# A change to a kernel

A Trainium2 kernel in raw Bass. Each change is traced through the code before it is run; then its result is given, and at the end why.

## The inputs

From the reference program:

~~~python
kernel_name = 'mk_adaln_ffn_d2_seqx_r8_230b3b'
~~~

The reference program's inputs, by name, type and shape:

~~~text
x: float32 [8, 256, 128]
itok_B_0_2: int32 [8]
itok_B_0_8: int32 [8]
L0_cond_W1: float32 [128, 32]
L0_cond_b1: float32 [32]
L0_cond_v: float32 [32]
L0_ffn_gate_weight: float32 [8, 128]
L0_ffn_w1: float32 [8, 512, 128]
L0_ffn_b1: float32 [8, 512]
L0_ffn_w2: float32 [8, 128, 512]
L0_ffn_b2: float32 [8, 128]
L1_cond_W1: float32 [10, 128, 32]
L1_cond_b1: float32 [10, 32]
L1_cond_W2: float32 [10, 32, 128]
L1_cond_b2: float32 [10, 128]
L1_cond_gamma: float32 [10, 128]
L1_cond_beta: float32 [10, 128]
L1_ffn_gate_w: float32 [128, 8]
L1_ffn_w1: float32 [8, 128, 512]
L1_ffn_b1: float32 [8, 512]
L1_ffn_w2: float32 [8, 512, 128]
L1_ffn_b2: float32 [8, 128]
L1_ffn_gamma: float32 [128]
L1_ffn_beta: float32 [128]
~~~

## The kernel

This version passes the check below. Parts that the changes do not touch are left out, as marked.

~~~python
import numpy as np
import concourse.bass as bass
from concourse import mybir
from contextlib import ExitStack
F32 = mybir.dt.float32
F32R = mybir.dt.float32r
BF16 = mybir.dt.bfloat16
F16 = mybir.dt.float16
I32 = mybir.dt.int32
U32 = mybir.dt.uint32
ACT = mybir.ActivationFunctionType
ALU = mybir.AluOpType
AX = mybir.AxisListType
B, S, D, E, H, A = 8, 256, 128, 8, 512, 32
N = B * S
NT = N // 128
NG = 4
# ... lines 18 to 21 left out
NB = 2
BB = NT // NB
TPB = BB * 2 + E - 1
CAP = BB * 128
NSX = E * CAP + (E - 1) * 128
NSY = 2 * CAP + NSX
ROW = 2 * D + 2
EB16 = 2048 + 256
# ... lines 30 to 36 stand in the diff
NYO = 16
LOADS = 8
def l0_steps():
    out = [(e, [0, 1]) for e in range(E)]
# ... lines 41 to 46 left out
SLOW = 1.25
MID = {
    "x1T": 0.0, "x1c": 0.3, "h": 1.9, "hr": 2.9, "ad": 4.6, "xa": 5.6, "st1": 6.4, "rs1": 7.9, "n1": 8.0,
    "x2": 9.3, "st2": 10.6, "rs2": 12.1, "n2": 12.2, "xn": 13.6, "hi": 14.6, "nT": 15.3, "nTc": 15.6, "lo": 15.7,
# ... lines 51 to 59 stand in the diff
    NTL = NB * TPB
    UNITS, upos, uwid = [], [], []
    p = 0.0
    for s, (e, gs) in enumerate(STEPS):
# ... lines 64 to 81 left out
        first_slot, before, held, ptr = [], [], [None] * n, 0
# ... lines 83 to 115 left out
    with ExitStack() as ctx:
        def sb(name, shape, dt=F32):
            return ctx.enter_context(nc.sbuf_tensor(name, shape, dt))
        def sem(name):
            return ctx.enter_context(nc.semaphore(name))
        scx = [nc.dram_tensor(f"sorted_in{i}", [NSX, ROW // 2], F32, kind="Internal").ap() for i in range(NB)]
        scy = [nc.dram_tensor(f"sorted_out{i}", [NSY, D], F32, kind="Internal").ap() for i in range(NB)]
        acc = sb("acc", [128, NT, D + 1])
        first = sb("first", [128, 2 * N + 8 * 2 * S])
        xT = first[:, 0:N]
# ... lines 126 to 135 stand in the diff
        identb = sb("identb", [128, 128], BF16)
        identh = sb("identh", [128, 128], F16)
        onesb = sb("onesb", [128, 128], BF16)
        mg = sb("mg", [128, B * 257])
# ... lines 140 to 162 left out
        gw0 = sb("gw0", [D, E])
        gw1 = sb("gw1", [D, E])
        L32 = sb("L32", [128, NT * E])
        L2 = sb("L2", [128, NT * E])
# ... lines 167 to 179 stand in the diff
        xh = sb("xh", [128, N], F16)
        xl = sb("xl", [128, N], F16)
# ... lines 182 to 187 stand in the diff
        cb1 = sb("cb1", [A, B])
        cw2 = sb("cw2", [A + 1, B, D])
        fgb = sb("fgb", [128, 2, D])
        hTs = sb("hTs", [A + 1, 512])
# ... lines 192 to 214 left out
        OB = sb("OB", [128, BB, E], BF16)
# ... lines 216 to 234 left out
        ld = {}
        def load_sem(name):
            ld[name] = sem("ld_" + name)
            return ld[name]
# ... lines 239 to 245 left out
        s_w0h = sem("s_w0h")
        s_w0 = sem("s_w0")
        s_w16h = sem("s_w16h")
        s_w16 = sem("s_w16")
        s_bxh = sem("s_bxh")
        s_bx = sem("s_bx")
        s_raw = [sem(f"s_raw{i}") for i in range(2)]
        s_out = sem("s_out")
        t_rk = sem("t_rk")
        t_ix = sem("t_ix")
        t_te = sem("t_te")
        t_pad = sem("t_pad")
        t_ext = [sem(f"t_ext{k}") for k in range(2)]
        t_sc = [[[sem(f"t_sc{b}{k}{z}") for z in range(2)] for k in range(2)] for b in range(NB)]
        t_xr = [sem(f"t_xr{i}") for i in range(NX)]
        t_tr = sem("t_tr")
        t_xt = sem("t_xt")
        t_xe = sem("t_xe")
        t_yo = sem("t_yo")
        t_so = [sem(f"t_so{i}") for i in range(NYO)]
        t_yg = [sem(f"t_yg{i}") for i in range(NB * 4)]
# ... lines 267 to 271 left out
        p_col = sem("p_col")
# ... lines 273 to 281 left out
        p_lc = sem("p_lc")
        p_one = sem("p_one")
        b_cnt = sem("b_cnt")
        b_sum = sem("b_sum")
        b_upd = sem("b_upd")
# ... lines 287 to 315 left out
        def link(eng, who, ins):
            c = chain[who]
            c[1] += 1
            ins.then_inc(c[0], 1)
            eng.wait_ge(c[0], c[1])
        Q = {k: [] for k in ("pe", "act", "dve", "pool", "sp")}
        def at(q, pos, fn):
            Q[q].append((pos, len(Q[q]), fn))
        def spread(q, who, pos, step, parts):
            reached = {}
            for n, part in enumerate(parts):
                def fn(eng, n=n, part=part):
                    if n:
                        eng.wait_ge(chain[who][0], reached["n"])
                    ins = part(eng)
                    if n < len(parts) - 1:
                        chain[who][1] += 1
                        reached["n"] = chain[who][1]
                        ins.then_inc(chain[who][0], 1)
                at(q, pos + step * n, fn)
        def mid_pos(name, g):
            return M0[g] + MID[name] / UNIT_US * (SLOW if g < 2 else 1.0)
# ... lines 338 to 344 stand in the diff
                continue
            if x in KEPT_RES:
                pos = PG + 1.5 + KEPT * KEPT_RES.index(x)
# ... lines 348 to 368 left out
        done1 = {g: last_term(g, ("y", "b2", "x2", "moe")) for g in range(NG)}
        misc = []
        for b in range(B):
            misc.append((PB[b], ("po", b), (p_no, b + 1)))
# ... lines 373 to 379 stand in the diff
            misc.append((mid_pos("x1T", g), ("x1T", g), (m_x1, g + 1)))
            misc.append((mid_pos("h", g), ("h", g), (m_hs, 2 * g + 2)))
            misc.append((mid_pos("ad", g), ("ad", g), (m_xa, g + 1)))
            misc.append((mid_pos("nT", g), ("nT", g), (m_nTc, g + 1)))
            misc.append((mid_pos("lg", g), ("lg", g), (m_d, g + 1)))
            misc.append((mid_pos("rk", g), ("rk", g), (t_te, g // 2 + 1) if g % 2 else (t_ix, g + 1)))
# ... lines 386 to 392 stand in the diff
            mb[key] = (6 + i, held[i][1])
            held[i] = (pos + HOLD.get(key[0], 0.8), free)
        mpos = {key: pos for pos, key, _ in misc}
        def misc_bank(eng, key):
            i, free = mb[key]
            if free is not None:
                eng.wait_ge(free[0], free[1])
# ... lines 400 to 418 left out
        def pe_m1(u):
# ... lines 420 to 425 left out
            def tile(pe):
                if v == 0:
                    pe.wait_ge(s_w16, E)
                    pe.wait_ge(s_bx, 1)
                    pe.wait_ge(ld["kb"], 16)
# ... lines 431 to 443 left out
            def dense(pe):
                e, gs = STEPS[v]
                if c == 0:
                    pe.wait_ge(s_w0, e + 1)
# ... lines 448 to 460 left out
        def result_read(eng, x):
            kind, v, q = x
            if kind == "tile":
                eng.wait_ge(t_yo, v + 1)
            elif x in KEPT_RES:
                eng.wait_ge(s_ysv, KEPT_RES.index(x) + 1)
            else:
                eng.wait_ge(s_acc, where[("y", x)] + 1)
# ... lines 469 to 503 left out
        def act_gelu(u):
            kind, v, c = UNITS[u]
            def fn(act):
# ... lines 507 to 512 stand in the diff
                    act.activation(dst, src, ACT.Gelu, scale=1.0 / (WS * XS)).then_inc(s_g, 1)
                    return
                e, gs = STEPS[v]
                act.activation(dst, src, ACT.Gelu_apprx_tanh, bias=b1f[:, e * 4 + c:e * 4 + c + 1],
                               scale=1.0 / (WS0 * XS0)).then_inc(s_g, 1)
            return fn
        def h16_free(eng, u):
# ... lines 520 to 525 stand in the diff
                h16_free(act, u)
                act.activation(wide(h16, h16_at[u], u), wide(h32, h32_at[u], u), ACT.Copy, scale=HS).then_inc(s_hi, 1)
            return fn
        def lo_part(u):
            def fn(dve):
                dve.wait_ge(s_hi, u + 1)
                h16_free(dve, u)
                dve.scalar_tensor_tensor(wide(l16, h16_at[u], u), wide(h32, h32_at[u], u), HS, wide(h16, h16_at[u], u),
                                         ALU.mult, ALU.subtract).then_inc(s_lo, 1)
# ... lines 535 to 542 left out
        def keep(n):
            x = KEPT_RES[n]
            def fn(act):
                if n == 0:
                    act.wait_ge(p_po, B)
                act.wait_ge(s_m2, m2_count[(last_unit[x[:2]], x[2])])
                act.activation(ysv[:, n, :], bank[4 + res_of[x] % 2], ACT.Copy).then_inc(s_ysv, 1)
# ... lines 550 to 554 left out
        def before(dve, i):
# ... lines 556 to 559 left out
            else:
                dve.wait_ge(ld["xtm"], 16)
        def gated(i, x):
            def fn(dve):
# ... lines 564 to 566 left out
                dve.wait_ge(b_upd, 17)
                if x in KEPT_RES:
                    n = KEPT_RES.index(x)
                    dve.wait_ge(s_ysv, n + 1)
                    src = ysv[:, n, :]
                else:
                    dve.wait_ge(s_m2, m2_count[(last_unit[x[:2]], q)])
                    src = bank[4 + res_of[x] % 2]
# ... lines 575 to 582 left out
        def add_b2(i, g):
            def fn(dve):
                before(dve, i)
                dve.wait_ge(b_b2, g + 1)
                o = bank[mb[("b2", g)][0]].rearrange("p (t d) -> p t d", t=4)
                dve.tensor_tensor(group_acc(g), group_acc(g), o, ALU.add).then_inc(s_acc, 1)
            return fn
        def add_x2(i, g):
            def fn(dve):
                before(dve, i)
                dve.wait_ge(m_x2, g + 1)
                dve.tensor_tensor(group_acc(g), group_acc(g), x2[:, :, :], ALU.add).then_inc(s_acc, 1)
            return fn
        def add_moe(i, v):
            g, k = v
            def fn(dve):
                before(dve, i)
                dve.wait_ge(t_yg[2 * g + k], 16)
                for j in range(4):
                    z = 4 * (g % 2) + j
                    last = dve.scalar_tensor_tensor(acc_of(4 * g + j), yg[:, g // 2, k, z, :], wk[:, g // 2, k, z:z + 1],
                                                    acc_of(4 * g + j), ALU.mult, ALU.add)
                last.then_inc(s_acc, 1)
            return fn
        for i, (pos, kind, v) in enumerate(terms):
# ... lines 608 to 644 stand in the diff
        def w16_high(k):
            def fn(act):
                act.wait_ge(s_raw[k % 2], 16 * (k // 2 + 1))
                act.activation(w16_part(k, 0), raw_of(k), ACT.Copy, scale=WS).then_inc(s_w16h, 1)
# ... lines 649 to 668 stand in the diff
        def bias_high(act):
            act.wait_ge(ld["bx"], 16)
            act.activation(bx, braw, ACT.Copy, scale=KBS).then_inc(s_bxh, 1)
        def bias_low(dve):
            dve.wait_ge(s_bxh, 1)
            dve.wait_ge(ld["kb"], 32)
            link(dve, "dve", dve.tensor_scalar(bx, bx, lom[:, :], None, ALU.mult))
            dve.scalar_tensor_tensor(bx, braw, KBS, bx, ALU.mult, ALU.subtract).then_inc(s_bx, 1)
# ... lines 677 to 703 stand in the diff
            act.dma_start(ident[:, :], t["ident"]).then_inc(ld["ident"], 16)
# ... lines 705 to 712 stand in the diff
            sp.dma_start(gw1[:, :], t["gw1"]).then_inc(load_sem("gw1"), 16)
            sp.dma_start(fgb[:, :, :].rearrange("p k d -> p (k d)"), t["fgb"].to_broadcast([128, 2 * D])).then_inc(load_sem("fgb"), 16)
            sp.dma_start(iota8[:, :, :], t["iota8"]).then_inc(load_sem("iota8"), 16)
            s0 = load_sem("kb")
            sp.dma_start(kb[:, :], t["kb"]).then_inc(s0, 16)
            sp.dma_start(lom[:, :], t["lom"]).then_inc(s0, 16)
            s0 = load_sem("sort")
            sp.dma_start(triu[:, :], t["triu"]).then_inc(s0, 16)
            sp.dma_start(it128[:, :], t["it128"]).then_inc(s0, 16)
            sp.dma_start(region[:, :], t["region"]).then_inc(s0, 16)
            sp.dma_start(tokid[:, :, :], t["tokid"]).then_inc(s0, 16)
            sp.dma_start(identh[:, :], t["identh"]).then_inc(load_sem("identh"), 16)
            s0 = load_sem("lang")
            sp.wait_ge(p_no, B)
            for b in range(B):
                r = sp.value_load(lid[0:1, b:b + 1], min_val=0, max_val=LANGS - 1)
                sp.dma_start(cw1[:, b, :], t["cw1"][bass.ds(r, 1), :, :].rearrange("a p c -> p (a c)")).then_inc(s0, 16)
                sp.dma_start(cb1[:, b:b + 1], t["cb1"][bass.ds(r, 1), :].rearrange("a p -> p a")).then_inc(s0, 16)
                sp.dma_start(cw2[:, b, :], t["cw2"][bass.ds(r, 1), :, :].rearrange("a p c -> p (a c)")).then_inc(s0, 16)
                sp.dma_start(gbc[:, b, :], t["gbc"][bass.ds(r, 1), :].to_broadcast([128, 2 * D])).then_inc(s0, 16)
        NPAD = 8
        PR = NSX // NPAD
        def pad(b, n):
            def fn(sp):
                sp.dma_start(scx[b][n * PR:n * PR + PR, :], t["pad"][n * PR:n * PR + PR, :]).then_inc(t_pad, 16)
            return fn
        at("sp", 14, sp_later)
        for b in range(NB):
            for n in range(NPAD):
                at("sp", (26 if b == 0 else 100) + 2.4 * n, pad(b, n))
        EB = [0, 1, 2, 3, 4, 5, 4, 5]
        def warm(pe, n):
            for _ in range(n):
                pe.matmul(bank[7][:, 0:128], onesb[:, :], onesb[:, :], start=True, stop=True)
        def pe_prologue(pe):
            pe.wait_ge(p_one, 1)
            warm(pe, WARM[0])
            pe.wait_ge(ld["c0"], 48)
            for g in range(NG):
                pe.wait_ge(ld[f"x{g}"], 16)
# ... lines 753 to 759 left out
            pe.wait_ge(ld["ident"], 16)
# ... lines 761 to 764 left out
        def exponent(b):
            def fn(pe):
                if b == 0:
                    warm(pe, WARM[1])
                    pe.wait_ge(p_m, 1)
                    pe.wait_ge(ld["identb"], 16)
                pe.wait_ge(ld[f"mask{b}"], 16)
                if b == 5:
                    pe.wait_ge(p_col, 1)
# ... lines 774 to 781 left out
        def pooled(b):
            def fn(pe):
                o = misc_bank(pe, ("po", b))
                if b == 0:
                    pe.wait_ge(ld["xtm"], 16)
                    pe.wait_ge(p_one, 2)
                pe.wait_ge(p_ex, 2 * b + 2)
                for j in range(2):
                    for l in range(2):
                        last = pe.matmul(o[:, j * 256:j * 256 + D + 1], ETa[:, b, l * S + j * 128:l * S + j * 128 + 128],
                                         acc[:, 2 * b + l, :], start=(l == 0), stop=(l == 1))
                last.then_inc(p_po, 1)
            return fn
        def trans(b):
            def fn(pe):
                o = misc_bank(pe, ("pt", b))
                pe.wait_ge(p_no, b + 1)
                for j in range(2):
                    last = pe.transpose(o[:, j * 128:j * 128 + 128], ptm[:, b % 2, j * 128:j * 128 + 128], ident[:, :])
                last.then_inc(p_tr, 1)
            return fn
        def logit(b):
            def fn(pe):
                o = misc_bank(pe, ("pl", b))
                if b == 0:
                    pe.wait_ge(ld["gw0"], 16)
                pe.wait_ge(p_ev, b + 1)
                for j in range(2):
                    last = pe.matmul(o[:, j * E:j * E + E], pT[:, b % 2, j * 128:j * 128 + 128], gw0[:, :],
                                     start=True, stop=True)
                last.then_inc(p_lg, 1)
            return fn
        def evac(b):
            def fn(act):
                act.wait_ge(p_tr, b + 1)
                if b >= 2:
                    act.wait_ge(p_lg, b - 1)
                    act.wait_ge(p_x, b - 1)
                act.activation(pT[:, b % 2, :], bank[mb[("pt", b)][0]][:, 0:256], ACT.Copy).then_inc(p_ev, 1)
            return fn
        def norm(b):
            def fn(dve):
                def ln(ins):
                    link(dve, "dve", ins)
                pb = bank[mb[("po", b)][0]]
                dve.wait_ge(p_po, b + 1)
                if b >= 2:
                    dve.wait_ge(p_tr, b - 1)
                ln(dve.tensor_tensor(rr[:, b % 2, 0, :], pb[:, D:512:256], maskt[:, b, 512:514], ALU.mult))
                ln(dve.reciprocal(rr[:, b % 2, 1, :], rr[:, b % 2, 0, :]))
                for j in range(2):
                    last = dve.tensor_scalar(ptm[:, b % 2, j * 128:j * 128 + 128], pb[:, j * 256:j * 256 + D],
                                             rr[:, b % 2, 1, j:j + 1], None, ALU.mult)
                last.then_inc(p_no, 1)
            return fn
        def xsplit(b):
            def fn(dve):
                dve.wait_ge(p_ev, b + 1)
                o_h = xh[:, b * S:b * S + S]
                o_l = xl[:, b * S:b * S + S]
                link(dve, "dve", dve.tensor_scalar(o_h, pT[:, b % 2, :], XS0, None, ALU.mult))
                dve.scalar_tensor_tensor(o_l, pT[:, b % 2, :], XS0, o_h, ALU.mult, ALU.subtract).then_inc(p_x, 1)
            return fn
        def logcopy(b):
            def fn(dve):
                dve.wait_ge(p_lg, b + 1)
                dve.tensor_copy(L32[:, 2 * b * E:2 * b * E + 2 * E], bank[mb[("pl", b)][0]][:, 0:2 * E]).then_inc(p_lc, 1)
# ... lines 849 to 859 left out
        def act_prologue(act):
            act.wait_ge(p_one, 1)
            act.activation(junk[0:1, 0, 0:1], onesb[0:1, 0:1], ACT.Tanh)
            act.wait_ge(ld["c0"], 48)
# ... lines 864 to 872 stand in the diff
                                   bias=scol[:, l * B + i:l * B + i + 1], scale=-1.0).then_inc(p_ex, 1)
                if i == B - 1:
                    act.wait_ge(ld["b1f0"], 16)
# ... lines 876 to 880 left out
        def dve_prologue(dve):
            def ln(ins):
                link(dve, "dve", ins)
            dve.memset(onesb[:, :], 1.0).then_inc(p_one, 1)
# ... lines 885 to 887 left out
            dve.wait_ge(ld["c0"], 48)
# ... lines 889 to 891 left out
            dve.wait_ge(ld["ty"], 16)
            dve.tensor_scalar(is_t[:, 0:1], ty[:, :], 0.0, None, ALU.is_equal)
            ln(dve.tensor_scalar(is_t[:, 1:2], ty[:, :], 1.0, None, ALU.is_equal))
            ln(dve.tensor_tensor(is_t[:, 3:4], is_t[:, 0:1], is_t[:, 1:2], ALU.add))
# ... lines 896 to 901 stand in the diff
            ln(dve.tensor_tensor_scan(pre[:, 1:S + 1], rows[:, :], rows[:, :], -BIG, ALU.max, ALU.max))
            ln(dve.tensor_tensor_scan(suf[:, S:0:-1], rows[:, ::-1], rows[:, ::-1], -BIG, ALU.max, ALU.max))
            dve.wait_ge(p_sc, 2)
            dve.tensor_copy(scol[:, :], bank[5][:, 0:NT]).then_inc(p_col, 1)
            ln(dve.tensor_tensor(cl[:, :], pre[:, 0:S], suf[:, 2:S + 2], ALU.max))
            ln(dve.tensor_scalar(cl[:, :], cl[:, :], is_t[:, 2:3], None, ALU.mult))
            ln(dve.scalar_tensor_tensor(cl[:, :], pre[:, 1:S + 1], is_t[:, 0:1], cl[:, :], ALU.mult, ALU.add))
            ln(dve.scalar_tensor_tensor(mrow, suf[:, 1:S + 1], is_t[:, 1:2], cl[:, :], ALU.mult, ALU.add))
            mr2 = mrow.unsqueeze(1).to_broadcast([B, 2, S])
# ... lines 911 to 932 stand in the diff
            def fn(pe):
                o = misc_bank(pe, ("bis", r))
# ... lines 935 to 942 stand in the diff
                def ln(ins):
                    link(dve, "dve", ins)
                o = bank[mb[("bis", r)][0]]
                dve.wait_ge(b_sum, r + 1)
                if r == 0:
# ... lines 948 to 977 stand in the diff
            pe.transpose(o[:, 0:128], G0[:, :], ident[:, :]).then_inc(b_gt, 1)
        def gates0_ev(act):
            act.wait_ge(b_gt, 1)
            act.activation(gT0[:, :], bank[mb[("gT0", 0)][0]][:, 0:128], ACT.Copy).then_inc(b_ev, 1)
        at("pe", PG + 3.0, gates0_T)
        at("act", PG + 3.0, gates0_ev)
        def b2_mm(g):
            def fn(pe):
                o = misc_bank(pe, ("b2", g))
                if g == 0:
                    pe.wait_ge(ld["b2d"], 16)
                    pe.wait_ge(b_ev, 1)
                r0 = 64 * (g // 2)
                pe.matmul(o[:, :], gT0[r0:r0 + 64, :], b2d[r0:r0 + 64, 512 * (g % 2):512 * (g % 2) + 512], start=True, stop=True)\
                    .then_inc(b_b2, 1)
# ... lines 993 to 995 left out
        def mid(g):
            bt, z = g // 2, g % 2
# ... lines 998 to 1006 left out
            def act_x1(act):
# ... lines 1008 to 1010 left out
                act.activation(x1T[:, :], bank[mb[("x1T", g)][0]], ACT.Copy).then_inc(m_x1, 1)
            def pe_h(pe):
                o = misc_bank(pe, ("h", g))
                if g == 0:
                    pe.wait_ge(ld["lang"], 16 * 4 * B)
# ... lines 1016 to 1019 left out
            def act_h(act):
                o = bank[mb[("h", g)][0]]
                act.wait_ge(m_h, g + 1)
                if g == 0:
                    act.wait_ge(ld["lang"], 16 * 4 * B)
# ... lines 1025 to 1038 left out
            def dve_xa(dve):
# ... lines 1040 to 1044 left out
                dve.tensor_tensor(xa[:, :, :], group_acc(g), o, ALU.add).then_inc(m_xa, 1)
# ... lines 1046 to 1067 left out
                def fn(pool):
                    pool.wait_ge(ready, g + 1)
                    link(pool, "pool", pool.tensor_scalar(rs[:, k, :], mv[:, k, :, 1], EPS, None, ALU.add))
                    pool.tensor_tensor(rs[:, k, :], rs[:, k, :], mhalf[:, :], ALU.pow).then_inc(done, 1)
# ... lines 1072 to 1133 left out
            def pe_lg(pe):
                o = misc_bank(pe, ("lg", g))
                if g == 0:
                    pe.wait_ge(ld["gw1"], 16)
# ... lines 1138 to 1145 left out
            def _(dve):
                dve.wait_ge(m_lg, g + 1)
                ins = dve.tensor_copy(lg[:, :, :], bank[mb[("lg", g)][0]][:, 0:4 * E].rearrange("p (t e) -> p t e", t=4))
                ins.then_inc(m_d, 1)
# ... lines 1150 to 1165 left out
            def _(dve):
                if g == 0:
                    dve.wait_ge(ld["iota8"], 16)
# ... lines 1169 to 1179 left out
            for i in range(4 * z, 4 * z + 4):
                @part
                def _(dve, i=i):
                    ins = dve.tensor_tensor(cumb[:, i + 1, :], cumb[:, i, :], OB[:, i, :], ALU.add)
                    if i == 4 * z + 3:
                        ins.then_inc(m_ob, 1)
                    return ins
            def act_th(act):
                act.wait_ge(m_dl, g + 1)
                act.activation(th[:, :], dl[:, :], ACT.Tanh, scale=0.5).then_inc(m_th, 1)
            def dve_wk(dve):
# ... lines 1191 to 1193 left out
                dve.tensor_scalar(wk[:, bt, 1, bl], th[:, :], s, s, ALU.mult, ALU.add).then_inc(m_wk, 1)
            def ext(k):
                def fn(dve):
                    if g == 0:
                        dve.wait_ge(ld["sort"], 64)
                    if k:
                        dve.wait_ge(t_sc[bt][0][z], 16 * 4)
                    else:
                        rows_free(dve)
                    dve.tensor_copy(xsu[:, bl, D:D + 1], tokid[:, k, bl].unsqueeze(2)).then_inc(t_ext[k], 1)
                return fn
            def pe_rank(pe):
                o = misc_bank(pe, ("rk", g))
                if g == 0:
                    pe.wait_ge(ld["sort"], 64)
# ... lines 1209 to 1225 left out
            def whole(dve):
                dve.tensor_copy(idx[:, bt, :, bl], pk[:, :, bl]).then_inc(t_ix, 1)
            def scatter(k, i):
                def fn(pool):
                    if i == 0:
                        pool.wait_ge(t_ext[k], g + 1)
                        if k == 0:
                            pool.wait_ge(t_ix, g + 1)
                            pool.wait_ge(m_lo, g + 1)
                            if z == 0:
                                pool.wait_ge(t_pad, 16 * NPAD * (bt + 1))
                    j = 4 * z + i
                    pool.indirect_dma_start(scx[bt], bass.IndirectOffsetOnAxis(idx[:, bt, k, j:j + 1], 0), xsf[:, j, :], None)\
                        .then_inc(t_sc[bt][k][z], 16)
                return fn
            at("pe", mpos[("x1T", g)], pe_x1T)
            at("act", pos("x1c"), act_x1)
            at("pe", mpos[("h", g)], pe_h)
# ... lines 1244 to 1271 left out
        def tile_table(b):
# ... lines 1273 to 1280 left out
                return dve.tensor_scalar(ci[:, :], bank[mb[("rk", g)][0]][:, 4 * E:5 * E], 127.0, None, ALU.add)
# ... lines 1282 to 1303 left out
            def _(dve):
                dve.tensor_scalar(tei[:, b, 0, :], tef[:, 0, :], float(E - 1), float(EB16), ALU.min, ALU.mult)
                dve.tensor_tensor(tei[:, b, 1, :], tef[:, 1, :], it128[:, :], ALU.add).then_inc(t_te, 1)
# ... lines 1307 to 1310 left out
        def tile(i):
# ... lines 1312 to 1314 left out
            def sp_in(sp):
# ... lines 1316 to 1324 left out
                sp.dma_start(xrf[:, i % NX, :], scx[b][bass.ds(r, 128), :]).then_inc(t_xr[i % NX], 16)
            def pe_t(pe):
                o = misc_bank(pe, ("t", i)).bitcast(F16)
                if i == 0:
                    pe.wait_ge(ld["identh"], 16)
# ... lines 1330 to 1333 left out
            def turned(eng):
                if i == 0 or i == TPB:
                    eng.wait_ge(s_bx, 1)
# ... lines 1337 to 1340 left out
            def act_x(act):
                src = turned(act)
                act.activation(xt[:, i % NX, :], src, ACT.Copy).then_inc(t_xt, 1)
            def dve_x(dve):
                src = turned(dve)
# ... lines 1346 to 1349 left out
            def dve_y(dve):
                if i >= NYO:
                    dve.wait_ge(t_so[i % NYO], 16 * (i // NYO))
# ... lines 1353 to 1355 left out
                dve.tensor_tensor(y, y, o[:, 0:D], ALU.add).then_inc(t_yo, 1)
            def pool_out(pool):
                pool.wait_ge(t_yo, i + 1)
                pool.wait_ge(t_xe, i + 1)
                pool.indirect_dma_start(scy[b], bass.IndirectOffsetOnAxis(xe[:, i, 0:1], 0), yo[:, i % NYO, :], None)\
                    .then_inc(t_so[i % NYO], 16)
# ... lines 1362 to 1372 left out
        def result_load(g, k):
            b, z = g // 2, g % 2
            def fn(sp):
                if z == 0 and k == 0:
                    for s in range(NYO):
                        sp.wait_ge(t_so[s], 16 * len([i for i in range(TPB * (b + 1)) if i % NYO == s]))
                    sp.wait_ge(s_m2, m2_count[M2[-1]] - NTL)
                r0 = k * CAP + z * 512
                sp.dma_start(yg[:, b, k, 4 * z:4 * z + 4, :], scy[b][r0:r0 + 512, :].rearrange("(t p) d -> p t d", p=128))\
                    .then_inc(t_yg[2 * g + k], 16)
            return fn
        def store(g):
            def fn(sp):
                sp.wait_ge(s_acc, done1[g])
                sp.dma_start(out[g * 512:g * 512 + 512, :].rearrange("(t p) d -> p t d", p=128), group_acc(g)).then_inc(s_out, 16)
# ... lines 1388 to 1397 left out
        def finish(sp):
            sp.wait_ge(s_out, 16 * NG)
# ... lines 1400 to 1423 left out
def constants():
# ... lines 1425 to 1438 left out
    pad = np.zeros((NSX, ROW // 2), np.uint32)
    pad[:, D] = 2 * CAP + np.arange(NSX)
    pad = pad.view(np.float32)
    kb = np.zeros((10, 640), np.float16)
# ... lines 1443 to 1458 stand in the diff
        "region": np.broadcast_to(CAP * np.arange(E, dtype=np.float32), (128, E)).copy(),
        "it128": np.broadcast_to(128 * np.arange(TPB, dtype=np.float32), (128, TPB)).copy(),
        "tokid": (np.arange(128)[:, None, None] + 128 * np.arange(2 * BB).reshape(1, 2, BB)).astype(np.uint32),
        "pad": pad,
# ... lines 1463 to 1517 left out
~~~

## The check

Each version is built for the chip and then run in the instruction-level simulator with its race detector on. The run must end, and the outputs must be finite and agree with the reference within bounds. A version can fail by a data race, a semaphore race, a deadlock, NaN or inf, wrong values, a read of memory that it has not written, or a refusal by the build. The simulator fills memory that was never written with NaN and refuses most reads of bytes that still belong to an earlier tile. The race detector takes semaphore waits and drains, with what follows from them, as order. Queue order serves between TensorE's matmuls and transposes, except in the row-tile case below; on another engine it does not order a compute instruction's write after an earlier compute instruction's read, whatever the distance. It also counts as data races, when nothing orders them, two engines on one PSUM bank and 32-partition quadrant, reads included; two matmuls from different row tiles of one tiling mode into one bank and quadrant; and two Pool instructions in which different Q7 cores both read or both write the same 16 partitions, the cores being counted from each operand's start partition. A wait on an engine's compute instruction covers its earlier compute instructions. Most reads of SBUF or PSUM bytes last written under another tensor's name are refused, padding included.

## Change 1, to the kernel above

~~~diff
--- before.py
+++ after.py
@@ -30,7 +30,7 @@
 WS, XS, HS = 64.0, 16.0, 8.0
 WS0, XS0 = 64.0, 64.0
 KBS = 32.0
-ND = 12
+ND = 14
 NH32 = 6
 NH16 = 8
 NX = 4
@@ -51,9 +51,10 @@
     "lg": 17.0, "acc": 14.0, "top": 18.0, "tanh": 19.3, "wk": 20.9, "rk": 21.2, "rkd": 21.5, "sc": 22.8, "ext1": 27.0,
 }
 KEPT = 1.5
-W0POS = [-36.05, -34.05, -33.05, -30.6, 3.4, 6.4, 9.4, 12.4]
-W0SP = [-60.0, -59.0, -50.0, -49.0, -48.0, -47.0, -46.0, -45.0, -44.0, -43.0]
-P16, W16 = 46.0, 3.7
+W0HI = [-99.0, -98.0, -97.0, -96.0, -95.0, -38.2, -36.2, -34.4]
+W0LO = [-99.6, -98.5, -98.4, -98.3, -98.2, -98.1, -33.5, -32.0]
+RP, BP, BU = 2.3, 1.1, 1.4
+P16, W16 = 6.0, 6.0
 WARM = [52, 50]
 def build_adaln_ffn(nc, t, out):
     STEPS = l0_steps()
@@ -126,10 +127,10 @@
         attn = first[0:A, N:2 * N]
         ETa = first[:, 2 * N:2 * N + 8 * 2 * S].rearrange("p (k s) -> p k s", k=8)
         ysv = first[:, 0:ND * 512].rearrange("p (s n) -> p s n", n=512)
-        late = first[:, ND * 512:2 * N + 8 * 2 * S]
-        yo = late[:, 0:NYO * D].rearrange("p (k d) -> p k d", d=D)
         w0 = sb("w0", [128, E * 2048], F16)
-        yg = w0[:, :].bitcast(F32)[:, 0:NB * 2 * BB * D].rearrange("p (b k t d) -> p b k t d", b=NB, k=2, d=D)
+        w0f = w0[:, :].bitcast(F32)
+        yg = w0f[:, 0:NB * 2 * BB * D].rearrange("p (b k t d) -> p b k t d", b=NB, k=2, d=D)
+        yo = w0f[:, 6144:6144 + NYO * D].rearrange("p (k d) -> p k d", d=D)
         w16 = sb("w16", [128, E * EB16], F16)
         wraw = sb("wraw", [128, 2, 1024])
         ident = sb("ident", [128, 128])
@@ -167,13 +168,12 @@
         junk = sb("junk", [128, 3, NT * E], BF16)
         G0 = sb("G0", [128, NT * E])
         G = sb("G", [128, NT * E])
-        cnt3 = sb("cnt3", [128, 2, 4], BF16)
+        cnt3 = sb("cnt3", [128, 2], BF16)
         bis = sb("bis", [128, 8])
         bisj = sb("bisj", [128, 4])
         inc_i = sb("inc_i", [128, 1], I32)
-        cur_i = sb("cur_i", [128, 2], I32)
-        cand = sb("cand", [128, 4], I32)
-        bitc = sb("bitc", [128, 16 * 3], I32)
+        bitc = sb("bitc", [128, 16 * 3 + 1], I32)
+        bitp = sb("bitp", [128, 16 * 3])
         gT0 = sb("gT0", [128, 128])
         b2d = sb("b2d", [128, 8 * D])
         b1f = sb("b1f", [128, 4 * E])
@@ -182,6 +182,10 @@
         h32 = sb("h32", [128, NH32, 512])
         h16 = sb("h16", [128, NH16, 512], F16)
         l16 = sb("l16", [128, NH16, 512], F16)
+        h16f, l16f = (x[:, :, :].rearrange("p k n -> p (k n)").bitcast(F32) for x in (h16, l16))
+        raw0 = [wraw[:, 0, :], wraw[:, 1, :]] \
+            + [h32[:, 2 * k:2 * k + 2, :].rearrange("p k n -> p (k n)") for k in range(3)] \
+            + [h16f[:, 0:1024], h16f[:, 1024:2048], l16f[:, 0:1024]]
         kb = sb("kb", [10, 512 + 128], F16)
         lom = sb("lom", [10, 1])
         cw1 = sb("cw1", [D, B, A])
@@ -338,7 +342,7 @@
         PB = [-34.5, -32.8, -31.1, -29.4] + [-2.35 + 1.5 * b for b in range(B - 4)]
         PD = [0.1, 2.0, 2.1, 2.2, 4.0, 4.1]
         B0 = PB[B - 1] + PD[5] + 0.3
-        PG = B0 + 39.45
+        PG = B0 + RP * 16 + BU + 1.2
         terms = []
         for x in RES:
             if x[0] != "dense":
@@ -373,7 +377,7 @@
             misc.append((PB[b] + PD[1], ("pt", b), (p_ev, b + 1)))
             misc.append((PB[b] + PD[4], ("pl", b), (p_lc, b + 1)))
         for r in range(17):
-            misc.append((B0 + 3.2 + 2 * r, ("bis", r), (b_upd, r + 1)))
+            misc.append((B0 + RP * r + BP, ("bis", r), (b_upd, r + 1)))
         misc.append((PG, ("gT0", 0), (b_ev, 1)))
         for g in range(NG):
             misc.append((b2_pos[g], ("b2", g), (s_acc, where[("b2", g)] + 1)))
@@ -386,7 +390,7 @@
         for i in range(NTL):
             misc.append((tpos(i) - 2.2, ("t", i), (t_xt, i + 1)))
         misc.sort(key=lambda x: x[0])
-        HOLD = {"bis": 1.8, "rk": 2.0, "ad": 2.0, "h": 1.4}
+        HOLD = {"bis": 1.2, "rk": 2.0, "ad": 2.0, "h": 1.4}
         mb, held = {}, [(-1e9, None), (-1e9 + 1, None)]
         for pos, key, free in misc:
             i = 0 if held[0][0] <= held[1][0] else 1
@@ -507,6 +511,8 @@
                 act.wait_ge(s_m1, u + 1)
                 if h32_before[u] is not None:
                     act.wait_ge(s_lo, h32_before[u] + 1)
+                else:
+                    act.wait_ge(s_w0, E)
                 src = psA[:, m1_bank[u] * 512:(m1_bank[u] + uwid[u]) * 512]
                 dst = wide(h32, h32_at[u], u)
                 if kind == "tile":
@@ -520,6 +526,9 @@
             if h16_before[u] is not None:
                 w = h16_before[u]
                 eng.wait_ge(s_m2, m2_count[(w, parts_of[w][-1])])
+            else:
+                eng.wait_ge(s_w0h, E)
+                eng.wait_ge(s_w0, E)
         def hi_part(u):
             def fn(act):
                 act.wait_ge(s_g, u + 1)
@@ -608,37 +617,36 @@
             make = {"y": gated, "b2": add_b2, "x2": add_x2, "moe": add_moe}[kind]
             at("dve", pos, make(i, v))
         ORDER16 = [0, 1, 2, 3, 4, 5, 6, 7]
-        NL = E
-        def w_pos(k):
-            return W0POS[k] if k < NL else P16 + W16 * (k - NL)
-        def raw_read(eng, k):
-            if k < NL:
-                eng.wait_ge(s_w0, k + 1)
-            else:
-                eng.wait_ge(s_w16, k - NL + 1)
-        def load_w(k):
+        def load_w0(k):
             def fn(sp):
-                if k >= 2:
-                    raw_read(sp, k - 2)
-                if k < NL:
-                    src = t["w_0"][:, k, :]
-                else:
-                    src = t["w_1"][:, ORDER16[k - NL], :]
-                sp.dma_start(wraw[:, k % 2, :], src).then_inc(s_raw[k % 2], 16)
+                sp.dma_start(raw0[k], t["w_0"][:, k, :]).then_inc(load_sem(f"w{k}"), 16)
             return fn
         def w0_high(k):
             def fn(act):
-                act.wait_ge(s_raw[k % 2], 16 * (k // 2 + 1))
-                act.activation(w0[:, k * 2048:k * 2048 + 1024], wraw[:, k % 2, :], ACT.Copy, scale=WS0).then_inc(s_w0h, 1)
+                act.wait_ge(ld[f"w{k}"], 16)
+                act.activation(w0[:, k * 2048:k * 2048 + 1024], raw0[k], ACT.Copy, scale=WS0).then_inc(s_w0h, 1)
             return fn
         def w0_low(k):
             def fn(dve):
                 dve.wait_ge(s_w0h, k + 1)
-                dve.scalar_tensor_tensor(w0[:, k * 2048 + 1024:k * 2048 + 2048], wraw[:, k % 2, :], WS0,
+                dve.scalar_tensor_tensor(w0[:, k * 2048 + 1024:k * 2048 + 2048], raw0[k], WS0,
                                          w0[:, k * 2048:k * 2048 + 1024], ALU.mult, ALU.subtract).then_inc(s_w0, 1)
             return fn
+        for k in range(E):
+            at("act", W0HI[k], w0_high(k))
+            at("dve", W0LO[k], w0_low(k))
+        def w_pos(k):
+            return P16 + W16 * k
+        def load_w16(k):
+            def fn(sp):
+                if k >= 2:
+                    sp.wait_ge(s_w16, k - 1)
+                else:
+                    sp.wait_ge(s_w0, k + 1)
+                sp.dma_start(wraw[:, k % 2, :], t["w_1"][:, ORDER16[k], :]).then_inc(s_raw[k % 2], 16)
+            return fn
         def w16_part(k, low):
-            o = ORDER16[k - NL] * EB16
+            o = ORDER16[k] * EB16
             return w16[:, o:o + 2048].rearrange("p (j z n) -> p j z n", z=2, n=128)[:, :, low, :]
         def raw_of(k):
             return wraw[:, k % 2, :].rearrange("p (j n) -> p j n", n=128)
@@ -649,20 +657,16 @@
             return fn
         def w16_low(k):
             def fn(dve):
-                dve.wait_ge(s_w16h, k - NL + 1)
+                dve.wait_ge(s_w16h, k + 1)
                 dve.scalar_tensor_tensor(w16_part(k, 1), raw_of(k), WS, w16_part(k, 0), ALU.mult, ALU.subtract).then_inc(s_w16, 1)
             return fn
-        for k in range(NL + E):
-            if k < NL:
-                at("act", w_pos(k), w0_high(k))
-                at("dve", w_pos(k) + 0.3, w0_low(k))
-            else:
-                at("act", w_pos(k) + 0.3, w16_high(k))
-                at("dve", w_pos(k) + 1.8, w16_low(k))
-            at("sp", W0SP[k] if k < NL + 2 else w_pos(k - 2) + 2.4, load_w(k))
+        for k in range(E):
+            at("act", w_pos(k) + 0.3, w16_high(k))
+            at("dve", w_pos(k) + 1.8, w16_low(k))
+            at("sp", w_pos(k - 2) + 2.4, load_w16(k))
         braw = wraw[0:10, :, :].rearrange("p a n -> p (a n)").rearrange("p (e n) -> p e n", e=E)
         bx = w16[0:10, :].rearrange("p (e n) -> p e n", e=E)[:, :, 2048:EB16]
-        PX = w_pos(NL + E - 1) + 3.0
+        PX = w_pos(E - 1) + 3.0
         def bias_load(sp):
             sp.wait_ge(s_w16, E)
             sp.dma_start(braw, t["bx"].rearrange("p (e n) -> p e n", e=E)).then_inc(load_sem("bx"), 16)
@@ -677,27 +681,39 @@
         at("sp", PX, bias_load)
         at("act", PX + 4.0, bias_high)
         at("dve", PX + 6.0, bias_low)
-        def sp_loads(sp):
-            for g in range(NG):
+        def load_x(g):
+            def fn(sp):
                 if g == 0:
                     s0 = load_sem("c0")
                     sp.dma_start(w1c[:, :], t["w1c"]).then_inc(s0, 16)
                     sp.dma_start(b1c[:, :], t["b1c"]).then_inc(s0, 16)
                     sp.dma_start(vc[:, :], t["vc"]).then_inc(s0, 16)
                 sp.dma_start(xT[:, g * 512:g * 512 + 512], t["xT"][:, g * 512:g * 512 + 512]).then_inc(load_sem(f"x{g}"), 16)
+            return fn
+        def load_ids(sp):
             s0 = load_sem("ids")
             sp.dma_start(tyr[:, :], t["itype"].rearrange("(a n) -> a n", a=1)).then_inc(s0, 16)
             sp.dma_start(lid[:, :], t["ilang"].rearrange("(a n) -> a n", a=1)).then_inc(s0, 16)
-            sp.wait_ge(s0, 32)
-            for b in range(B):
+        def load_mask(b):
+            def fn(sp):
+                if b == 0:
+                    sp.wait_ge(ld["ids"], 32)
                 r = sp.value_load(tyr[0:1, b:b + 1], min_val=0, max_val=2)
                 sp.dma_start(maskt[:, b, :], t["maskt"][bass.ds(r, 1), :, :].rearrange("a p c -> p (a c)"))\
                     .then_inc(load_sem(f"mask{b}"), 16)
+            return fn
         def sp_loads2(sp):
             sp.dma_start(acc[:, :, 0:D], t["xtm"]).then_inc(load_sem("xtm"), 16)
             sp.dma_start(gw0[:, :], t["gw0"]).then_inc(load_sem("gw0"), 16)
             sp.dma_start(b1f[:, :], t["b1_0"]).then_inc(load_sem("b1f0"), 16)
-            sp.dma_start(bitc[:, :], t["bitc"]).then_inc(load_sem("bitc"), 16)
+            s0 = load_sem("bitc")
+            sp.dma_start(bitc[:, :], t["bitc"]).then_inc(s0, 16)
+            sp.dma_start(bitp[:, :], t["bitp"]).then_inc(s0, 16)
+        first_loads = [load_x(0), load_x(1), load_x(2), load_x(3), load_ids, load_w0(0), load_w0(1),
+                       load_mask(0), load_w0(2), load_mask(1), load_w0(3), load_mask(2), load_mask(3), load_w0(4),
+                       load_mask(4), load_mask(5), load_w0(5), load_mask(6), load_mask(7), sp_loads2, load_w0(6), load_w0(7)]
+        for n, fn in enumerate(first_loads):
+            at("sp", -100 + 0.1 * n, fn)
         for name in ("ident", "ty", "sel", "identb"):
             load_sem(name)
         def act_loads(act):
@@ -705,8 +721,6 @@
             act.dma_start(ty[:, :], t["itype"].rearrange("(n a) -> n a", a=1)).then_inc(ld["ty"], 16)
             act.dma_start(sel[:, :], t["sel"]).then_inc(ld["sel"], 16)
             act.dma_start(identb[:, :], t["identb"]).then_inc(ld["identb"], 16)
-        at("sp", -100, sp_loads)
-        at("sp", -59.5, sp_loads2)
         at("act", -101, act_loads)
         def sp_later(sp):
             sp.dma_start(b2d[:, :], t["b2d"]).then_inc(load_sem("b2d"), 16)
@@ -864,9 +878,10 @@
             for g in range(NG):
                 act.wait_ge(p_at, g + 1)
                 act.activation(attn[:, g * 512:g * 512 + 512], bank[g][0:A, :], ACT.Tanh, bias=b1c[:, :]).then_inc(p_th, 1)
-            act.wait_ge(p_col, 1)
         def act_exponent(i):
             def fn(act):
+                if i == 0:
+                    act.wait_ge(p_col, 1)
                 act.wait_ge(p_pm, i + 1)
                 for l in range(2):
                     act.activation(ETa[:, i, l * S:l * S + S], bank[EB[i]][:, l * S:l * S + S], ACT.Exp,
@@ -896,6 +911,9 @@
             ln(dve.tensor_scalar(is_t[:, 2:3], is_t[:, 3:4], -1.0, 1.0, ALU.mult, ALU.add))
             dve.wait_ge(ld["sel"], 16)
             dve.tensor_copy(selr[:, :], sel)
+        def dve_scans(dve):
+            def ln(ins):
+                link(dve, "dve", ins)
             dve.wait_ge(p_sc, 1)
             dve.tensor_copy(rows, bank[4][0:B, 0:S]).then_inc(p_row, 1)
             dve.wait_ge(p_row, 1)
@@ -911,22 +929,23 @@
             ln(dve.tensor_copy(mh[:, :, :], mr2))
             dve.tensor_tensor(ml[:, :, :], mr2, mh[:, :, :].bitcast(F32), ALU.subtract).then_inc(p_m, 1)
         at("dve", -100, dve_prologue)
+        at("dve", -99, dve_scans)
         NALL = N * E
         T_POS = NALL - KTH + 1
+        def bis_n(r):
+            return 3 if r > 1 else 1
+        def bis_sign(dve):
+            dve.wait_ge(ld["bitc"], 32)
+            dve.wait_ge(p_lc, B)
+            dve.tensor_scalar(junk[:, 0, :], L32[:, :], 0.0, None, ALU.is_ge, ALU.add, accum_out=cnt3[:, 0:1])\
+                .then_inc(b_cnt, 1)
         def bis_count(r):
-            def fn(dve):
-                def ln(ins):
-                    link(dve, "dve", ins)
-                if r == 0:
-                    dve.wait_ge(ld["bitc"], 16)
-                    dve.wait_ge(p_lc, B)
-                    dve.tensor_scalar(junk[:, 0, :], L32[:, :], 0.0, None, ALU.is_ge, ALU.add, accum_out=cnt3[:, 0, 0:1])\
-                        .then_inc(b_cnt, 1)
-                    return
-                dve.wait_ge(b_upd, r)
-                for i in range(3 if r > 1 else 1):
-                    last = dve.tensor_scalar(junk[:, i, :], L2[:, :], cand[:, i:i + 1].bitcast(F32), None, ALU.is_ge,
-                                             ALU.add, accum_out=cnt3[:, r % 2, i:i + 1])
+            def fn(pool):
+                n = bis_n(r)
+                pool.wait_ge(b_upd, r)
+                for i in range(n):
+                    k = 3 * r - 3 + i
+                    last = pool.tensor_scalar(junk[:, i, :], L2[:, :], bitc[:, k:k + 1].bitcast(F32), None, ALU.is_ge)
                 last.then_inc(b_cnt, 1)
             return fn
         def bis_sum(r):
@@ -935,8 +954,13 @@
                 if r == 0:
                     pe.wait_ge(p_one, 1)
                 pe.wait_ge(b_cnt, r + 1)
-                n = 3 if r > 1 else 1
-                pe.matmul(o[:, 0:n], onesb[:, :], cnt3[:, r % 2, 0:n], start=True, stop=True).then_inc(b_sum, 1)
+                if r == 0:
+                    pe.matmul(o[:, 0:1], onesb[:, :], cnt3[:, 0:1], start=True, stop=True).then_inc(b_sum, 1)
+                    return
+                n = bis_n(r)
+                for i in range(4):
+                    last = pe.matmul(o[:, 0:32 * n], onesb[:, :], junk[:, 0:n, 32 * i:32 * i + 32], start=(i == 0), stop=(i == 3))
+                last.then_inc(b_sum, 1)
             return fn
         def bis_update(r):
             def fn(dve):
@@ -948,30 +972,29 @@
                     ln(dve.tensor_scalar(bis[:, 0:1], o[:, 0:1], float(T_POS), None, ALU.is_lt))
                     ln(dve.tensor_scalar(bis[:, 1:2], bis[:, 0:1], -2.0, 1.0, ALU.mult, ALU.add))
                     ln(dve.tensor_scalar(bis[:, 2:3], bis[:, 0:1], float(KTH - T_POS), float(T_POS), ALU.mult, ALU.add))
-                    ln(dve.tensor_scalar(L2[:, :], L32[:, :], bis[:, 1:2], None, ALU.mult))
-                    ln(dve.memset(cur_i[:, :], 0))
-                    dve.tensor_copy(cand[:, 0:3], bitc[:, 0:3]).then_inc(b_upd, 1)
+                    dve.tensor_scalar(L2[:, :], L32[:, :], bis[:, 1:2], None, ALU.mult).then_inc(b_upd, 1)
                     return
-                n = 3 if r > 1 else 1
-                shift = 30 if r == 1 else 30 - 2 * (r - 1)
-                ln(dve.tensor_scalar(bisj[:, 0:n], o[:, 0:n], bis[:, 2:3], None, ALU.is_ge, ALU.add,
-                                     accum_out=bis[:, 3:4]))
-                ln(dve.tensor_scalar(inc_i[:, :], bis[:, 3:4], float(2 ** shift), None, ALU.mult))
-                ln(dve.tensor_tensor(cur_i[:, r % 2:r % 2 + 1], cur_i[:, (r + 1) % 2:(r + 1) % 2 + 1], inc_i[:, :],
-                                     ALU.bitwise_or))
+                n = bis_n(r)
+                ln(dve.tensor_reduce(bis[:, 5:5 + n], o[:, 0:32 * n].rearrange("p (c k) -> p c k", c=n), AX.X, ALU.add))
+                ln(dve.scalar_tensor_tensor(bisj[:, 0:n], bis[:, 5:5 + n], bis[:, 2:3], bitp[:, 3 * r - 3:3 * r - 3 + n],
+                                            ALU.is_ge, ALU.mult))
+                ln(dve.tensor_reduce(inc_i[:, :], bisj[:, 0:n], AX.X, ALU.max))
+                last = dve.tensor_tensor(bitc[:, 3 * r:49], bitc[:, 3 * r:49], inc_i[:, :].to_broadcast([128, 49 - 3 * r]),
+                                         ALU.bitwise_or)
                 if r < 16:
-                    dve.tensor_tensor(cand[:, 0:3], bitc[:, 3 * r:3 * r + 3],
-                                      cur_i[:, r % 2:r % 2 + 1].to_broadcast([128, 3]), ALU.bitwise_or)\
-                        .then_inc(b_upd, 1)
+                    last.then_inc(b_upd, 1)
                 else:
-                    ln(dve.tensor_scalar(bis[:, 4:5], cur_i[:, 0:1].bitcast(F32), bis[:, 1:2], None, ALU.mult))
+                    ln(last)
+                    ln(dve.tensor_scalar(bis[:, 4:5], bitc[:, 48:49].bitcast(F32), bis[:, 1:2], None, ALU.mult))
                     ln(dve.scalar_tensor_tensor(G0[:, :], L32[:, :], bis[:, 4:5], L32[:, :], ALU.is_ge, ALU.mult))
                     dve.tensor_scalar(G[:, :], G0[:, :], 1.0 / (WS0 * HS), None, ALU.mult).then_inc(b_upd, 1)
             return fn
+        at("dve", B0, bis_sign)
         for r in range(17):
-            at("dve", B0 + 2 * r, bis_count(r))
+            if r:
+                at("pool", B0 + RP * r, bis_count(r))
             at("pe", mpos[("bis", r)], bis_sum(r))
-            at("dve", B0 + 2 * r + 0.9, bis_update(r))
+            at("dve", B0 + RP * r + BU, bis_update(r))
         def gates0_T(pe):
             o = misc_bank(pe, ("gT0", 0))
             pe.wait_ge(b_upd, 17)
@@ -1443,16 +1466,19 @@
     for k in range(8):
         kb[k, (k % 4) * 128:(k % 4) * 128 + 128] = WS * XS / KBS
     kb[8:10, 512:640] = WS * HS / KBS
-    bits = np.zeros((16, 3), np.int64)
-    bits[0] = [1 << 30, 0, 0]
-    for r in range(1, 16):
-        bits[r] = [k << (30 - 2 * r) for k in (1, 2, 3)]
+    bits = np.zeros(49, np.int64)
+    power = np.zeros(48, np.float32)
+    for r in range(16):
+        for k in range(3 if r else 1):
+            bits[3 * r + k] = (k + 1) << (30 - 2 * r)
+            power[3 * r + k] = (k + 1) * 2.0 ** (30 - 2 * r)
     return {
         "maskt": bf(maskt),
         "sel": sel.reshape(B, B * 128),
         "ident": np.eye(128, dtype=np.float32),
         "identb": bf(np.eye(128)),
-        "bitc": np.broadcast_to(bits.reshape(1, 48).astype(np.int32), (128, 48)).copy(),
+        "bitc": np.broadcast_to(bits.astype(np.int32), (128, 49)).copy(),
+        "bitp": np.broadcast_to(power, (128, 48)).copy(),
         "iota8": np.broadcast_to(np.arange(E, dtype=np.float32), (128, 4, E)).copy(),
         "triu": bf(np.triu(np.ones((128, 128)), 1)),
         "identh": np.eye(128, dtype=np.float16),
~~~

### Trace

**Step 1: the diff, hunk by hunk.**
- `ND` goes from 12 to 14, which widens `ysv` and the kept results.
- `W0HI`/`W0LO` replace `W0POS`/`W0SP`. `RP, BP, BU` are new, and `P16, W16` take new values.
- `yo` moves from `first` to `w0f[:, 6144:...]`.
- `cnt3` becomes [128,2]. `cur_i` and `cand` go, `bitc` is 49 wide, `bitp` is new.
- `raw0` holds eight staging views over `wraw`, `h32`, `h16`, `l16`.
- `PG`, the `bis` positions and `HOLD` are retimed.
- `act_gelu` and `h16_free` gain else-branches on `s_w0` and `s_w0h`.
- The layer-0 weights get semaphores `w0`..`w7`. The layer-1 weights keep `s_raw`.
- The SP loads are split. The `p_col` wait moves into `act_exponent(0)`. The scans become a separate DVE item.
- The bisection counts on Pool and sums `junk` on PE. The update ORs into `bitc`.

**Step 2: the extents.** `first` has 4096 + 4096 = 8192 columns and `ysv` takes 14*512 = 7168. `w0f` has 16384/2 = 8192 fp32 columns. `yg` takes 2*2*8*128 = 4096 and `yo` takes 6144..6144+2048 = 8192. All are in range, and `yg` and `yo` are disjoint.

**Step 3: `ysv` slots 12 and 13.** Columns 6144..7167 lie over `ETa` k=4,5. Can ACT overwrite them before PE has read them? `keep(0)` has `act.wait_ge(p_po, B)`, so all eight `pooled` passes are complete. That also orders ACT's own earlier `ETa` writes. The old `yo` no longer stands there. Closed.

**Step 4: `yo` over experts 6 and 7 of `w0`.** Could a tile result be written while a dense matmul still reads that weight? The tile's own `s_m2` wait sits in left-out lines of `dve_y`. The printed `result_load` waits for `m2_count[M2[-1]] - NTL` before overwriting `w0` with `yg`. That matches the 46 tile units coming last in M2. TensorE matmuls complete in program order, so a tile's m2 implies every dense read is done. ACT's high writes precede the DVE low writes through `s_w0h`. All of this is under the name `w0`. The unit order itself is unprinted, so a small doubt stays.

**Step 5: the raw staging.** `h32` is 6*512, giving three 1024-column pieces. `h16` as fp32 is 2048 columns, giving two, and `l16` gives one. With `wraw` that makes eight. The first GELU into `h32` waits `s_w0 >= 8`. `w0_low(k)` waits `s_w0h >= k+1`, so `s_w0 = 8` covers both the ACT reads and the DVE reads of every stage. `h16_free` takes the same waits for `h16` and `l16` on both writers. A later slot use waits on an earlier unit that already passed these. No write overtakes a read.

**Step 6: can `s_w0 >= 8` deadlock?** ACT highs sit at -99, -98, -97, -96, -95, -38.2, -36.2, -34.4. DVE lows sit at -99.6, -98.5..-98.1, -33.5, -32.0. Both sequences are increasing in k.
- DVE `w0_low(0)` precedes `dve_scans`. ACT high(0) must then not need the scans, and it does not, because `p_col` moved to `act_exponent(0)`. The printed part of the ACT prologue needs only `p_one`, `c0` and `p_at`.
- DVE low(5) blocks until ACT -38.2. The scans and `p_m` are already out by then. `norm(0)` at about -34.4 is first needed by PE work after -34.5.
- ACT highs 1 to 4 wait only for SP DMAs, and SP's early list waits only for `ids`.
No cycle shows.

**Step 7: the layer-1 weights.** `load_w16(0)` and `(1)` wait `s_w0 >= 1` and `2`, which free `wraw` halves 0 and 1. `load_w16(2)` at SP 8.4 waits `s_w16 >= 1`, from DVE 7.8 after ACT 6.3. `load_w16(7)` at 38.4 waits for 6, from DVE low(5) at 37.8. `s_raw[k % 2]` reaches 16*(k//2+1), and successive loads on one semaphore are separated by a wait on the reader. The bias load waits `s_w16 >= 8`.

**Step 8: the bisection's semaphores.** `b_cnt` is raised by DVE for r=0 and by Pool afterwards. Can one wait be met by either? Pool r=1 waits `b_upd >= 1`, after `b_sum` 1, after PE's wait on `b_cnt >= 1`. Each increment follows the previous wait, so no semaphore race arises. Every later round repeats the Pool, PE, DVE loop, so `b_upd` ends at 17.

**Step 9: the bisection's memory.**
- Pool round r rewrites `junk` only after `b_upd >= r`, which is after PE's reads.
- It reads `bitc[3r-3..]`. Update r writes `bitc[3r:49]` after `b_sum`, and Pool r+1 waits for it.
- DVE's next OR reads the previous OR's output across its wait on `b_sum`, which follows from that `b_upd`. The same loop orders the `inc_i` rewrite.
- Pool's last increment covers its two earlier instructions, and all operands start at partition 0.
- The PSUM bank is released by `b_upd`, after the linked reduce has read it.

**Step 10: values.** Round 1 tests 1<<30. Round 2 tests 1,2,3<<28, and round 16 tests 1,2,3<<0. Columns: r=16 reads 45..47 and ORs into 48:49, width 1, which began as 0. The powers are at most 3*2^28 or 2^30, exact in fp32 and int32. Counts fall as candidates rise, so MAX of the passing increments is the right digit. `bis[:, 5:8]` fits width 8. Four matmuls accumulate 32 columns per candidate with start at i=0 only, and the reduce sums 32 partials of at most 512, exactly. The result equals the old search.

**Step 11: operand rules.** Pool's `tensor_scalar` reads SBUF only, with an fp32 [P,1] scalar. PE takes bf16 on both sides, with a 3-D moving view of up to 96 columns into a 2-D output. The element counts agree. DVE's `tensor_reduce` MAX writes fp32 values as int32; MAX does not accumulate rounding. The Trainium skill does not say how a builder treats either shape or dtype, so a little risk stays. The bisection's new `scalar_tensor_tensor` on DVE takes no PSUM input.

**Step 12: loads and space.** `ld["bitc"]` waits 32 for two DMAs, the full count. Pool's `bitc` and DVE's `bitp` reads follow it. SBUF growth is near 150 bytes per partition. Eight semaphores are added.

**Step 13: the weighing.** No printed line gives a fault. The riskiest new access is `yo` over the layer-0 weights. It is closed by in-order m2 completion behind the tile's own `s_m2` wait. Next comes raw staging in `h32`/`h16`/`l16`, closed by `act.wait_ge(s_w0, E)` and the `h16_free` else-branch. The forecast is a pass, with residual risk in unprinted aliases and builder checks.

Verdict before the run: it passes the check (chance of passing: 77 in 100).

### Result

The version failed with a semaphore race.

~~~text
SemaphoreRace: Pool (I-12065) waits for semaphore $119 t_pad >= 128, which can be met by SP (I-453) (incremented it to 112), SP (I-454) (incremented it to 128) and also by SP (I-463) (incremented it to 240), SP (I-464) (incremented it to 256): on hardware the wait may pass after either.
~~~

## Trying a fix

Pool's `t_pad >= 128` is batch 0's scatter wait, `16 * NPAD * (bt + 1)`. SP raises that one semaphore to 112 and 128 for batch 0, then to 240 and 256 for batch 1. The printed `pad` makes SP wait for nothing, so batch 1's increments need an order from another SP wait. Formerly `bias_load` at 74.9 waited for `s_w16` 8, raised at DVE 73.7. `P16, W16 = 6.0, 6.0` moves them to 51 and 49.8, likely too early to give that order. Either batch 1's increments must follow Pool's wait, or they must follow the counted increments. An SP wait for 128 before batch 1's first pad supplies the second without tying SP to Pool or adding a semaphore.

~~~diff
--- before.py
+++ after.py
@@ -749,4 +749,6 @@
         def pad(b, n):
             def fn(sp):
+                if b and n == 0:
+                    sp.wait_ge(t_pad, 16 * NPAD * b)
                 sp.dma_start(scx[b][n * PR:n * PR + PR, :], t["pad"][n * PR:n * PR + PR, :]).then_inc(t_pad, 16)
             return fn
~~~

All eight batch 1 increments now follow the full 128 of batch 0, so none can stand in for a counted one. The later wait for 256 counts all sixteen. SP waits only for DMAs that it has already issued, so the wait cannot close a cycle, and semaphore count and space stay the same. What remains is a second fault that this message hid, in an order that also rested on the late layer-1 loads, or in the new bisection. Chance of passing: 77 in 100.

The patched version passed the check.

The run confirms that `sp.wait_ge(t_pad, 16 * NPAD * b)` closes the race and that no further fault shows in the check; the patched version was not run on a chip. It does not test which wait gave the order before the change, which rests partly on left-out lines. The patch cures the fault. It gives up overlap between the two pad groups, and SP work behind that wait is held too.

## Why change 1 failed

An increment that a wait does not count is safe when it is ordered after that wait, or after all the increments that the wait counted. The failing version gave the second pad group neither order.

The kernel before change 1 shared the semaphore too. What protected it was likely only the timing of the layer-1 weights. If so, that order was a side effect.

The chip is exposed as well: the Trainium skill's DMA page says that two DMAs in flight on one semaphore can satisfy a wait before the first has landed. A late pad could then overwrite scattered rows (not run).

The trace in hindsight. No step visited `t_pad`. Step 7 came nearest: it checked that the moved `load_w16` and `bias_load` waits protect `wraw`, but not what else those SP waits had ordered. Step 8 asked the race question for `b_cnt` only, and step 13's "No printed line gives a fault" rested on that; its forecast of a pass was wrong.

The printed code offered the warning. `pad` puts both halves on `t_pad`, at SP 26 to 42.8 and 100 to 116.8. After the diff, the only SP wait with a printed position between the two groups is that of `bias_load`; before, waits of the layer-1 loads, at 48.4 to 66.9, stood there too. Asking which wait makes SP's second group follow either Pool's first `t_pad` wait or the landing of the first group would have found no printed one. The patched version prints such a wait. The numbers in steps 2, 7 and 10 recount correctly.

To carry over. When a change moves or removes waits on a queue that issues DMAs, or moves the work that those waits wait for, list every semaphore which that queue raises in several groups, and check that something still orders each later group after the consumer's wait for the earlier one, or after the earlier group's full count. A partial total on a shared DMA semaphore is safe with one of these orders.
